# A change to a kernel

A Trainium2 kernel in raw Bass. Each change is traced through the code before it is run; then its result is given, and at the end why.

## The inputs

From the reference program:

~~~python
kernel_name = 'mk_gnn_preln_d4_gnn_r16_04ef42'
~~~

The reference program's inputs, by name, type and shape:

~~~text
x: float32 [3125, 64]
src: int32 [100000]
dst: int32 [100000]
edge_attr_64: float32 [100000, 64]
L0_gnn_Wl: float32 [64, 64]
L0_gnn_Wr: float32 [64, 64]
L0_gnn_att: float32 [1, 4, 16]
L0_gnn_W1: float32 [64, 128]
L0_gnn_b1: float32 [64]
L0_gnn_W2: float32 [64, 64]
L0_gnn_b2: float32 [64]
L1_gnn_W1: float32 [192, 64]
L1_gnn_b1: float32 [64]
L1_gnn_W2: float32 [192, 64]
L1_gnn_b2: float32 [64]
L2_gnn_W: float32 [64, 128]
L2_gnn_b: float32 [64]
L3_gnn_W_att: float32 [64, 512]
L3_gnn_att_src: float32 [8, 64]
L3_gnn_att_dst: float32 [8, 64]
L3_gnn_bias_att: float32 [64]
L3_gnn_W1: float32 [64, 128]
L3_gnn_b1: float32 [128]
L3_gnn_W2: float32 [128, 64]
L3_gnn_b2: float32 [64]
L3_gnn_ln1_g: float32 [64]
L3_gnn_ln1_b: float32 [64]
L3_gnn_ln2_g: float32 [64]
L3_gnn_ln2_b: float32 [64]
~~~

## The kernel

This version passes the check below. Parts that the changes do not touch are left out, as marked.

~~~python
import concourse.bass as bass
from concourse import mybir
from contextlib import ExitStack
import numpy as np
N, D, E = 3125, 64, 100000
P = 128
NC = -(-N // P)
NF = N // P
NR = N - NF * P
NP = NC * P
EP = P
EC = 784
# ... lines 13 to 29 left out
SWL = 1 << LL
NGB = GT * P // P
KEYEND = (NC << 19) | 4095
RP, RB, RK = 216, 8, 4
RH = RB // 2
TB = RB * RK
NBL = RP // RB
NB0, NB3 = 2 * NBL, NBL
# ... lines 38 to 43 left out
H0, H3 = 4, 8
# ... lines 45 to 58 left out
GROUPS, ADDS = NBS + OVB * BT // 4, NC + OVB * BT // 4
TURNS = (NBS + OVB) // 4
KP = 14
NCW = NC + NC % 2
ULR = (0, 4, 9, 13, 18, 22, 26)
# ... lines 64 to 69 stand in the diff
assert CELLS + E // TE + 3 * (NC - 1) <= NTL <= SLOTS and NOV <= 512 and E + TE <= P * SWL
def build(nc, t, out):
    F, I, U, BF = mybir.dt.float32, mybir.dt.int32, mybir.dt.uint32, mybir.dt.bfloat16
    ALU, ACT, AX = mybir.AluOpType, mybir.ActivationFunctionType, mybir.AxisListType.X
    ctx = ExitStack()
    with ctx:
# ... lines 76 to 83 left out
        lin = nc.dram_tensor("lin_dram", (2, P * SWL), F).ap()
# ... lines 85 to 88 left out
        rows3 = nc.dram_tensor("rows3_dram", (P * RP + P + 1, W3), F).ap()
# ... lines 90 to 135 left out
        V3f = V3[:].rearrange("p t h d -> p (t h d)")
# ... lines 137 to 152 left out
        vdum = sb("vdum", [1, 4])
# ... lines 154 to 171 left out
        rend_u = sb("rend_u", [P, 3, NC], U)
# ... lines 173 to 200 left out
        X = sb("X", [P, NC, D])
        Hn = sb("Hn", [P, NC, D])
        M = sb("M", [P, NC * H3])
        AS = sb("AS", [P, NC, 2 * H3])
        b1c0 = sb("b1c0", [D, 1]); b1c3 = sb("b1c3", [2 * D, 1])
# ... lines 206 to 208 left out
        nbr_r = sb("nbr_r", [P, NC, D])
        deg = sb("deg", [P, NC])
# ... lines 211 to 220 left out
        T = area(6, 2)
        XC = arena2[:, 3328:3328 + NC * D].rearrange("p (c d) -> p c d", d=D)
        SQ = arena2[:, 3328 + NC * D:3328 + 2 * NC * D].rearrange("p (c d) -> p c d", d=D)
        T2 = area(4, 2)
        TT = [OHXf[:, q * 512:(q + 1) * 512] for q in range(2)]
        TB3 = arena[:, 0:NC * (D + H3)].rearrange("p (c d) -> p c d", d=D + H3)
        OUTN = XC
# ... lines 228 to 232 left out
        ST0 = V3f[:, 2176:2176 + 2 * (D + H0) * RB].rearrange("p (q x) -> p q x", q=2)
        V0 = V3f[:, 0:TB * (D + H0)].rearrange("p (t h e) -> p t h e", h=H0, e=D // H0 + 1)
# ... lines 235 to 237 left out
        TL0 = V3f[:, 0:2 * W0].rearrange("p (l w) -> p l w", l=2)
        F0 = V3f[:, 144:144 + 2 * W0].rearrange("p (l w) -> p l w", l=2)
        MR0 = V3f[:, 288:288 + 2 * (D + H0)].rearrange("p (l x) -> p l x", l=2)
        CX0 = [V3f[0:D + H0, 512 + 256 * k:768 + 256 * k] for k in range(6)]
        G3 = arena[:, 0:4 * TB * (D + H3)].rearrange("p (r t d) -> p r t d", r=4, d=D + H3)
        V3r = [OHXf[:, 0:4096], arena2[:, 1400:5496], OHXf[:, 4096:8192]]
        OW3 = arena2[:, 0:4 * RB * H3].rearrange("p (r f d) -> p r f d", r=4, d=H3)
# ... lines 245 to 250 stand in the diff
        FC0 = arena2[:, 320:320 + 4 * H0].rearrange("p (k l h) -> p k l h", k=2, l=2)
        FC3 = arena2[:, 1200:1200 + 2 * H3].rearrange("p (k h) -> p k h", k=2)
        Y8 = arena2[:, 1240:1240 + H3]
        CY3 = [OHXf[0:H3, 4640 + 128 * k:4768 + 128 * k] for k in range(6)]
# ... lines 255 to 262 left out
        F1 = sb("F1", [D, 2 * D]); F2 = sb("F2", [2 * D, D])
        attb = sb("attb", [P, D])
        bias = sb("bias", [P, 5, D])
        lnb = sb("lnb", [P, 5, D])
        acc = pst("acc", [P, 4 * 512])
        pw = pst("pw", [P, 1024])
        accw, pu = pw[:, 0:512], pw[:, 512:1024]
        pt = pst("pt", [P, 1024])
        pairs_ps, attb_ps = pt[:, 512:512 + P // 2], pt[:, 512 + P // 2:512 + P // 2 + D]
# ... lines 272 to 277 stand in the diff
        class Heads:
            def __init__(self, x, H, width, G, OW, SO, table, before):
                self.x, self.H, self.width, self.G, self.OW, self.SO, self.table = x, H, width, G, OW, SO, table
                self.run = table - H
# ... lines 282 to 284 left out
            def runs(self, q):
                return RUNS[:, q, 0:self.H * RB].rearrange("p (h f) -> p f h", f=RB)
        heads0 = Heads("a", H0, D, G0, OW0, [SO0[:, 0], SO0[:, 1]], W0, 0)
        heads3 = Heads("d", H3, H3, G3, OW3, SO3, W3, NB0)
# ... lines 289 to 295 stand in the diff
        S = {x: sem("s_" + x) for x in names}
        attr_v = t["edge_attr_64"][0:EF * EP, :].rearrange("(p j) d -> p j d", p=EP)
        attr_x = t["edge_attr_64"][EF * EP:E, :].rearrange("(p j) d -> p j d", j=1)
        block = ctx.enter_context(nc.Block())
# ... lines 300 to 309 left out
        def after(eng, which, val):
            if not (isinstance(val, int) and val <= 0):
                eng.wait_ge(which, val)
# ... lines 313 to 327 left out
        def spans(eng, n, ahead, step, cut=4, between=None):
            def at(i, t):
                step(lambda d: Group(i, t + d) if not (isinstance(i, int) and 4 * i + t + d >= n) else None)
# ... lines 331 to 382 left out
        def sort_part(g):
            rest = len(edge_sort) - SORT_FRONT
# ... lines 385 to 417 left out
        def _(sp):
# ... lines 419 to 422 left out
            sp.dma_start(X[:, 0:NF, :], t["x"][0:NF * P, :].rearrange("(c p) d -> p c d", p=P)).then_inc(S["xin"], 16)
            sp.dma_start(X[0:NR, NF, :], t["x"][NF * P:N, :]).then_inc(S["xin"], 16)
# ... lines 425 to 436 left out
            sp.dma_start(F1[:], t["L3_gnn_W1"]).then_inc(S["wts"], 16)
            sp.dma_start(F2[:], t["L3_gnn_W2"]).then_inc(S["wts"], 16)
            sp.dma_start(attb[:], t["L0_gnn_att"].rearrange("o h d -> o (h d)").to_broadcast([P, D])).then_inc(S["wts"], 16)
            for k, name in enumerate(("L0_gnn_b2", "L1_gnn_b1", "L1_gnn_b2", "L2_gnn_b", "L3_gnn_b2")):
                sp.dma_start(bias[:, k, :], t[name].unsqueeze(0).to_broadcast([P, D])).then_inc(S["wts"], 16)
            for k, name in enumerate(("L3_gnn_bias_att", "L3_gnn_ln1_g", "L3_gnn_ln1_b", "L3_gnn_ln2_g", "L3_gnn_ln2_b")):
                sp.dma_start(lnb[:, k, :], t[name].unsqueeze(0).to_broadcast([P, D])).then_inc(S["wts"], 16)
            sp.dma_start(b1c0[:], t["L0_gnn_b1"].unsqueeze(1)).then_inc(S["wts"], 16)
            sp.dma_start(b1c3[:], t["L3_gnn_b1"].unsqueeze(1)).then_inc(S["wts"], 16)
# ... lines 446 to 476 left out
            for k, (first, rest) in enumerate(((cw[5][:, 0:NC], masks[0][0:1]), (cw[4][:, 0:NC], masks[1][0:1]))):
                sp.dma_start(cells[k, 0:CELLS].rearrange("(d j) -> d j", j=NC), first).then_inc(S["tbs"], 16)
                sp.dma_start(cells[k:k + 1, CELLS:NTL], rest).then_inc(S["tbs"], 16)
# ... lines 480 to 483 left out
            for l in range(2):
                sp.wait_ge(S["sorted"], l + 1)
                sp.dma_start(lin[l].rearrange("(p x) -> p x", p=P), SBL[l_at]).then_inc(S["lnd"], 16)
                sp.wait_ge(S["lnd"], 16 * (l + 1))
                sp.dma_start(LB[:, l, :], lin[l][0:P * RP * RK].rearrange("(p x) -> p x", p=P)).then_inc(S["lbi"], 16)
# ... lines 489 to 542 left out
            for r in range(3):
                def cells_in(a):
                    if isinstance(a.g, int) and a.g < 4:
                        after(sp, S["cmm"], (r - 1) * GROUPS + NBS + 4 * (OVB - 3 + a.g) if r else 0)
                    else:
                        sp.wait_ge(S["cmm"], r * GROUPS + a.g - 3)
                    if r == 0 and isinstance(a.g, int) and a.g == 0:
# ... lines 550 to 555 left out
                def rest_in(a):
                    early = isinstance(a.g, int) and a.g < 4
                    sp.wait_ge(S["cmm"], r * GROUPS + (NBS - 3 + a.g if early else NBS - 12 + a.g * 4))
# ... lines 559 to 565 left out
            rows3v = rows3[0:P * RP, :].rearrange("(p f) w -> p (f w)", p=P)
# ... lines 567 to 574 left out
                    sp.dma_start(rows3v[:, bass.ds(a.g * (RB * W3) + q * RH * W3, RH * W3)], SO3[q].rearrange("p f w -> p (f w)")
                                 ).then_inc(S[f"dwr{q}"], 16)
            spans(sp, NB3, 3, serve3)
            for q in range(2):
# ... lines 579 to 587 stand in the diff
            gp.iota(pidx_i[:, 7:8], [[0, 1]], base=0, channel_multiplier=1).then_inc(S["pix"], 1)
            gp.iota(ramp_i, [[1, NOV]], base=0, channel_multiplier=0).then_inc(S["pix"], 1)
            gp.memset(ones[:], 1.0).then_inc(S["const"], 1)
            gp.memset(zrow[:], 0.0).then_inc(S["const"], 1)
            gp.memset(pdum[:], 0.0).then_inc(S["pd"], 1)
            gp.memset(X[:], 0.0).then_inc(S["x"], 1)
# ... lines 594 to 612 left out
            def scatter_recs(i, q):
                last = isinstance(i, int) and i == SG - 1 and q == 1
                gp.wait_ge(S[f"attr{q}"], (i + 1 + last) * 16)
                hold(S["recst"], (2 * i + q + 1) * 2, i * 2 + q + 1)
                for k in range(GT):
                    gp.indirect_dma_start(rec[:, :], bass.IndirectOffsetOnAxis(ap=rowst[:, q, k:k + 1], axis=0),
# ... lines 619 to 626 left out
            def row_of(ap):
                return bass.IndirectOffsetOnAxis(ap=ap, axis=0)
# ... lines 629 to 631 left out
            for l in range(2):
                for c in range(NC):
                    gp.indirect_dma_start(own0[:, :], row_of(rst_u[:, l, c:c + 1]), GL[:, c, :], None).then_inc(S["osc"], 16)
            held_for(S["tb"], 3 * 16)
            held_for(S["nfr"], 2)
            for l in range(2):
                gp.indirect_dma_start(ps[:, l, :], None, tabl[:, :], row_of(nfi[:, l:l + 1])).then_inc(S["psg"], 16)
            def gather_keys():
# ... lines 640 to 642 left out
                for k in range(NKB):
                    n = P if k < NKB - 1 else LASTP
                    gp.indirect_dma_start(TK[0:n, k * TE:(k + 1) * TE], None, windows, row_of(place[0:n, k:k + 1].bitcast(U))).then_inc(S["tkg"], 16)
            def gather(hd, n, table, taken):
                x = hd.x
                def rows(a):
                    taken(a)
                    hold(S[f"meta{a.r}"], hd.loads(a) * 16, held[0] + a.g)
                    for j in range(TB):
                        gp.indirect_dma_start(hd.G[:, a.r, j, :], None, table[:, :], row_of(jst[:, a.r, j:j + 1])).then_inc(S[f"rows{a.r}"], 16)
# ... lines 653 to 664 left out
            def taken0(a):
                after(gp, S["av"], a.g - 3)
# ... lines 667 to 669 left out
            for l in range(2):
                gp.indirect_dma_start(F0[:, l, :], None, rows0[:, :], row_of(fidx[:, l:l + 1])).then_inc(S["afg"], 16)
            held_for(S["afd"], 1)
            for l in range(2):
                gp.indirect_dma_start(rows0[:, :], row_of(fidx[:, l:l + 1]), F0[:, l, :], None).then_inc(S["afs"], 16)
            held_for(S["afs"], 2 * 16)
            for c in range(NC):
                for l in range(2):
                    gp.indirect_dma_start(E0[:, l, c, :], None, rows0[:, :], row_of(rend_u[:, l, c:c + 1])
                                          ).then_inc(S["aeg" if c < FIRST else "aeh"], 16)
            held_for(S["tsrc"], 6)
            for c in range(NC):
                gp.indirect_dma_start(own3[:, :], row_of(rst_u[:, 2, c:c + 1]), AS[:, c, H3:2 * H3], None).then_inc(S["dosc"], 16)
            held_for(S["tb"], 5 * 16)
            gp.indirect_dma_start(ps[:, 0, 0:H3], None, tabd[:, :], row_of(nfi[:, 0:1])).then_inc(S["dpsg"], 16)
            def taken3(a):
                after(gp, S["dvd"], RH * (a.g - 3))
                after(gp, S["dva"], RH * (a.g - 3))
            gather(heads3, NB3, tab[1], taken3)
            for q in range(2):
                held_for(S[f"dwr{q}"], 16 * NB3)
            gp.indirect_dma_start(F3, None, rows3[:, :], row_of(fidx[:, 2:3])).then_inc(S["dfg"], 16)
            held_for(S["dfd"], 1)
# ... lines 693 to 699 stand in the diff
            ntc, nln = [0], [0]
            def transposed(K, dst=None, frm=pt, part=range(-(-NC // 4))):
                for b in part:
                    m = min(4, NC - 4 * b) * P
                    act.wait_ge(S["tp"], ntc[0] + 1)
                    bank = (ntc[0] % 2) * 512
                    A.copy((T if dst is None else dst)[0:K, b * 512:b * 512 + m], frm[0:K, bank:bank + m]).then_inc(S["tc"], 1)
                    ntc[0] += 1
            def sqrt_(cs=slice(0, NC)):
                nln[0] += 1
                act.wait_ge(S["lnv"], nln[0])
                A.activation(st[:, 2, cs], st[:, 1, cs], ACT.Sqrt).then_inc(S["lns"], 1)
            def ff_up(n0, func, K, b1, part=range(8)):
                for g in part:
                    act.wait_ge(S["up"], n0 + g + 1)
                    A.activation(T2[0:K, g * 400:(g + 1) * 400], (pu, accw)[g % 2][0:K, 0:400], func, bias=b1[:]).then_inc(S["upc"], 1)
            sqrt_()
            act.wait_ge(S["wtp"], 1)
            A.copy(WT[0:D, :, :], pt[0:D, 0:5 * D].rearrange("p (k d) -> p k d", d=D)).then_inc(S["wtc"], 1)
            for k in (2, 4):
                A.copy(WT[D:2 * D, k, :], pt[D:2 * D, k * D:(k + 1) * D]).then_inc(S["wtc"], 1)
            transposed(D, TH)
            act.wait_ge(S["rows"], 1)
            def stage(i, q):
                after(act, S[f"scat{q}"], i * 16 * GT)
                c = bass.ds((i * 2 + q) * GT, GT)
                if isinstance(i, int) and i == SG - 1 and q == 1:
# ... lines 727 to 730 left out
                nc.scalar.copy(recst[:, q, :, D:D + 1], lof[0][:, c].unsqueeze(2)).then_inc(S["recst"], 1)
                nc.scalar.copy(rowst[:, q, :], rowidx[:, c]).then_inc(S["recst"], 1)
# ... lines 733 to 745 left out
            def exponentials(x, bufs, done=0):
                for k, buf in enumerate(bufs):
                    act.wait_ge(S[x + "cx"], done + k + 1)
                    A.activation(buf, buf, ACT.Exp).then_inc(S[x + "cb"], 1)
# ... lines 750 to 752 left out
            def weights0(a):
# ... lines 754 to 756 left out
                A.activation(dc[:, a.q, 0, 0:H0], dc[:, a.q, 0, 0:H0], ACT.Exp).then_inc(S["ax"], 1)
                act.wait_ge(S["ae"], 2 * a.g + 2)
                A.activation(wexp_ps, ew[:, a.q, 0:TB * H0].rearrange("p (t h o) -> p t h o", h=H0, o=1), ACT.Exp).then_inc(S["ax"], 1)
# ... lines 760 to 763 left out
                for c in units_of(a):
                    act.wait_ge(S["mmm"], c.u + 1)
                    after(act, S[f"mo{c.slot}"], c.turn * 16)
                    A.copy(mst[:, c.slot, :], unit_bank(c.slot)).then_inc(S["mev"], 1)
# ... lines 768 to 773 left out
                after(act, S[f"awr{a.q}"], a.turn2 * 16)
                A.copy(SO0[:, a.q, :, D + H0:], RUNS[:, a.q, 0:H0 * RB].rearrange("p (h f) -> p f h", f=RB)).then_inc(S["aso"], 1)
                A.copy(SO0[:, a.q, :, 0:D + H0], ST0[:, a.q].rearrange("p (x f) -> p f x", f=RB)).then_inc(S["aso"], 1)
            first_attention(act, weights0)
            exponentials("a", [CX0[1], CX0[2], FC0])
            transposed(D, NRT, pw)
            exponentials("a", [FX0[:, :, 0:FIRST]], 3)
            transposed(2 * D, part=range(FIRST // 4))
            ff_up(0, ACT.Gelu, D, b1c0, range(FIRST * P // 400))
            exponentials("a", [FX0[:, :, FIRST:NC]], 4)
            transposed(2 * D, part=range(FIRST // 4, -(-NC // 4)))
            ff_up(0, ACT.Gelu, D, b1c0, range(FIRST * P // 400, 8))
            sqrt_()
            transposed(2 * D)
            transposed(2 * D)
            sqrt_()
            transposed(2 * D)
            sqrt_()
            transposed(D)
            def weights3(a):
                act.wait_ge(S["de"], 2 * a.g + 1)
                A.activation(dc[:, a.q], dc[:, a.q], ACT.Exp).then_inc(S["dx"], 1)
                act.wait_ge(S["de"], 2 * a.g + 2)
                A.activation(ew[:, a.q], ew[:, a.q], ACT.Exp).then_inc(S["dx"], 1)
                act.wait_ge(S["dx"], 2 * a.g + 2)
                for f in range(RH):
                    slot_taken3(act, a, f)
                    for k in range(8 - VA, 8):
                        t = f * 8 + k
                        for h in range(H3):
                            last = A.activation(V3r[vslot[f]][:, (k * H3 + h) * D:(k * H3 + h + 1) * D], G3[:, a.r, t, 0:D], ACT.Copy,
# ... lines 805 to 820 stand in the diff
            n = [0]
            def link(ins):
                n[0] += 1
                ins.then_inc(S["v"], 1)
                v.wait_ge(S["v"], n[0])
# ... lines 826 to 835 left out
            def centred(src, cs=slice(0, NC)):
                link(V.tensor_reduce(st[:, 0, cs], src, AX, ALU.add))
                link(V.tensor_scalar(st[:, 0, cs], st[:, 0, cs], 1.0 / D, None, ALU.mult))
                link(V.tensor_tensor(XC[:, cs], src, over(st[:, 0], cs), ALU.subtract))
            def variance(cs=slice(0, NC)):
                link(V.tensor_tensor(SQ[:, cs], XC[:, cs], XC[:, cs], ALU.mult))
                link(V.tensor_reduce(st[:, 1, cs], SQ[:, cs], AX, ALU.add))
                V.tensor_scalar(st[:, 1, cs], st[:, 1, cs], 1.0 / D, EPS, ALU.mult, ALU.add).then_inc(S["lnv"], 1)
            def scaled(cs=slice(0, NC)):
                nln[0] += 1
                v.wait_ge(S["lns"], nln[0])
                link(V.reciprocal(st[:, 3, cs], st[:, 2, cs]))
                link(V.tensor_tensor(XC[:, cs], XC[:, cs], over(st[:, 3], cs), ALU.mult))
            def gained(dst, g, b, cs=slice(0, NC)):
                shape = [P, cs.stop - cs.start, D]
                link(V.tensor_tensor(XC[:, cs], XC[:, cs], lnb[:, g, :].unsqueeze(1).to_broadcast(shape), ALU.mult))
                link(V.tensor_tensor(dst, XC[:, cs], lnb[:, b, :].unsqueeze(1).to_broadcast(shape), ALU.add))
            def norm(dst, src):
                centred(src)
                variance()
                scaled()
                link(V.tensor_scalar(dst, XC, 0.0, None, ALU.max))
            acc_n = acc[:, 0:NC * D].rearrange("p (c d) -> p c d", d=D)
# ... lines 859 to 874 left out
            V.memset(vdum[:, 0:1], 0.0).then_inc(S["ev"], 1)
            for b in range(NC):
                V.tensor_scalar(mask[b % 2], bkf[0], float(b), 0.0, ALU.is_equal, ALU.add, accum_out=cnt[:, b:b + 1]).then_inc(S["cnt"], 1)
# ... lines 878 to 883 left out
            V.tensor_scalar(t128, ones[0:NC, 0:EP], tcol[:, 0:1], float(GT * P), ALU.mult, ALU.mult).then_inc(S["tcol"], 1)
# ... lines 885 to 896 left out
            V.tensor_scalar(ctab[:, :], accw[0:1, 0:NG], float(NC - 1), None, ALU.min).then_inc(S["ctab"], 1)
# ... lines 898 to 922 left out
            V.tensor_scalar(rowidx[:, EF + 2:EF + 3], pidx_i[:, 7:8], float(P * (NTS + 2)), None, ALU.add).then_inc(S["rows"], 1)
            v.wait_ge(S["lin"], 1)
            V.tensor_copy(GL, acc_n).then_inc(S["tsrc"], 1)
            v.wait_ge(S["tsrc"], 1)
            V.memset(vdum[:, 0:1], 0.0).then_inc(S["ev"], 1)
# ... lines 928 to 935 left out
            def degree_ones(i, q):
                after(v, S["dgm"], i * 2 + q - 1)
                part = [0]
                def ones_of(o, values, wide, a, n):
# ... lines 940 to 943 left out
                    v.wait_ge(S["dg"], i * 12 + q * 6 + part[0])
# ... lines 945 to 956 left out
            v.wait_ge(S["lin"], 2)
# ... lines 958 to 965 left out
            quo, rest = lcol[:, 250:300], lcol[:, 300:350]
# ... lines 967 to 1055 left out
            def overflow_tables():
# ... lines 1057 to 1065 left out
                V.memset(vdum[:, 2:3], 0.0).then_inc(S["pre"], 1)
# ... lines 1067 to 1071 left out
            at, turned, banks = [0], [0], [0]
            def compare(bufs, dist, size):
                src, dst = bufs[at[0]], bufs[1 - at[0]]
                beside_sort()
                def halves(buf, lo, step):
# ... lines 1077 to 1080 left out
                if size is None:
                    V.tensor_tensor(halves(dst, 0, 0), halves(src, 0, 0), halves(src, 1, 0), ALU.min).then_inc(S["v"], 1)
                    n[0] += 1
                    v.wait_ge(S["v"], n[0])
                    V.tensor_tensor(halves(dst, 1, 0), halves(src, 0, 0), halves(src, 1, 0), ALU.max).then_inc(S["v"], 1)
# ... lines 1086 to 1098 left out
            def turn_over(bufs, m=None):
                V.memset(vdum[:, 0:1], 0.0).then_inc(S["srt"], 1)
# ... lines 1101 to 1121 left out
            for l in range(2):
# ... lines 1123 to 1135 left out
                V.memset(vdum[:, 0:1], 0.0).then_inc(S["srt"], 1)
                V.memset(vdum[:, 1:2], 0.0).then_inc(S["sorted"], 1)
            node, again, whole_, first_ = [lcol[:, 400 + RP * k:400 + RP * (k + 1)] for k in range(4)]
            for l in range(2):
# ... lines 1140 to 1158 left out
                V.memset(vdum[:, 2:3], 0.0).then_inc(S["met"], 1)
# ... lines 1160 to 1179 left out
            V.memset(vdum[:, 0:1], 0.0).then_inc(S["mlb"], 1)
# ... lines 1181 to 1198 left out
            V.memset(vdum[:, 1:2], 0.0).then_inc(S["cb"], 1)
# ... lines 1200 to 1206 left out
            def sort_more(a):
# ... lines 1208 to 1210 left out
                if a.g == SORTED_IN - 1:
                    assert at[0] == l_at
                    V.memset(vdum[:, 1:2], 0.0).then_inc(S["sorted"], 1)
            def units_ready():
# ... lines 1215 to 1219 left out
                V.tensor_scalar(o, o, cell14[0:LASTP, NKB - 1:NKB], None, ALU.subtract).then_inc(S["sub"], 1)
                for part in range(3):
                    v.wait_ge(S["sub"], 2 * part + 2)
# ... lines 1223 to 1229 left out
                    v.wait_ge(S["sub"], 2 * part + 3)
# ... lines 1231 to 1242 left out
            V.memset(vdum[:, 1:2], 0.0).then_inc(S["cb"], 1)
            def scores(hd, a, st, summed):
# ... lines 1245 to 1255 left out
                own = own_ps if H == H0 else OW[:, a.r]
# ... lines 1257 to 1277 left out
                V.tensor_tensor(dc[:, a.q, 1:RB, 0:H], dc[:, a.q, 1:RB, 0:H], run[:, 1:RB], ALU.subtract).then_inc(S[x + "e"], 1)
                if H == H3:
                    after(v, S["dva"], RH * (a.g - 1))
                V.tensor_tensor(ew[:, a.q, 0:TB * H].rearrange("p (f k h) -> p f k h", k=RK, h=H), sc[:, 0:TB * H].rearrange("p (f k h) -> p f k h", k=RK, h=H),
                                hd.runs(a.q).unsqueeze(2).to_broadcast([P, RB, RK, H]), ALU.subtract).then_inc(S[x + "e"], 1)
# ... lines 1283 to 1358 left out
            def exponential(x, k):
                V.memset(vdum[:, 3:4], 0.0).then_inc(S[x + "cx"], 1)
                v.wait_ge(S[x + "cb"], k)
# ... lines 1362 to 1373 left out
            V.memset(vdum[:, 3:4], 0.0).then_inc(S["act"], 1)
# ... lines 1375 to 1385 left out
            V.memset(vdum[:, 3:4], 0.0).then_inc(S["act"], 1)
# ... lines 1387 to 1396 left out
            for l in range(2):
                fv = F0[:, l, 0:w0]
                byh = lambda u: u.rearrange("p (h e) -> p h e", h=H0)
# ... lines 1400 to 1403 left out
            def bias_of(k):
                return bias[:, k, :].unsqueeze(1).to_broadcast([P, NC, D])
            v.wait_ge(S["lin"], 3)
            V.tensor_tensor(NBW[0], acc_n, bias_of(1), ALU.add).then_inc(S["act"], 1)
            v.wait_ge(S["act"], 3)
            link(V.tensor_tensor(X[:], X[:], bias_of(0), ALU.add))
            v.wait_ge(S["lin"], 4)
# ... lines 1411 to 1415 left out
            for k, cs in enumerate((slice(0, FIRST), slice(FIRST, NC))):
                n_ = cs.stop - cs.start
                v.wait_ge(S["aeg" if k == 0 else "aeh"], 2 * n_ * 16)
# ... lines 1419 to 1422 left out
                for l in range(2):
                    ev = E0[:, l, cs, 0:w0].rearrange("p c (h e) -> p c h e", h=H0)
# ... lines 1425 to 1428 left out
                for h in range(H0):
# ... lines 1430 to 1433 left out
                    else:
                        ins.then_inc(S["ev"], 1)
            v.wait_ge(S["lin"], 5)
            link(V.tensor_tensor(X[:], X[:], acc_n, ALU.add))
            def split_rows():
# ... lines 1439 to 1441 left out
                V.tensor_tensor(hspv[:, :, 2, :], SQ, hspv[:, :, 1, :], ALU.subtract).then_inc(S["tsrc"], 1)
            norm(Hn[:], X[:])
            split_rows()
            for r in range(3):
                link(V.tensor_copy(CAT[:, :, 0:D], Hn[:]))
                def take_chunk(a):
                    if a.t % 2:
                        v.wait_ge(S["cmm"], r * GROUPS + a.g + 1)
                        V.tensor_copy(SUM3[:, bass.ds(a.i * (6 * D) + (a.t // 2) * (3 * D), 3 * D)], group_sum(a.t // 2)).then_inc(S["cadd"], 1)
                quads(v, NBS, take_chunk)
                def add_group(a):
                    chunks = nc.values_load_multi_w_load_instructions(
                        itab[0:1, bass.ds(a.g * (BT // 4), BT // 4)], engines=[mybir.EngineType.DVE], min_val=0, max_val=NC - 1,
                        skip_runtime_bounds_check_because="the table is capped at the last chunk")[1]
                    for g in range(BT // 4):
                        done = a.g * (BT // 4) + g
                        o = SUM3[:, bass.ds(chunks[g] * (3 * D), 3 * D)]
                        v.wait_ge(S["cmm"], r * GROUPS + NBS + done + 1)
                        v.wait_ge(S["cadd"], r * ADDS + NC + done)
                        V.tensor_tensor(o, o, group_sum(g), ALU.add).then_inc(S["cadd"], 1)
                flat(OVB, add_group)
                v.wait_ge(S["cadd"], (r + 1) * ADDS)
# ... lines 1464 to 1467 left out
                V.memset(vdum[:, 0:1], 0.0).then_inc(S["ev"], 1)
                v.wait_ge(S["lin"], 6 + r)
# ... lines 1470 to 1482 left out
            V.memset(vdum[:, 0:1], 0.0).then_inc(S["ev"], 1)
            v.wait_ge(S["lin"], 9)
# ... lines 1485 to 1487 left out
            Mv = M[:].rearrange("p (c h) -> p c h", h=H3)
# ... lines 1489 to 1493 left out
            def states3(c, st, pair):
                for f in (2 * pair, 2 * pair + 1):
                    half, row = f // RH, f % RH
                    if row == 0:
                        after(v, S[f"dwr{half}"], c.g * 16)
# ... lines 1499 to 1501 left out
                    byh = lambda u: u[:, 0:H3 * D].rearrange("p (h d) -> p h d", h=H3)
                    st(V.tensor_tensor(byh(o), byh(before), dc[:, c.q, f].unsqueeze(2).to_broadcast([P, H3, D]), ALU.mult), wait=False)
# ... lines 1504 to 1526 left out
            def block3(a, c):
                if a:
                    st = Steps(v, "dc", 22, a.g)
                    def summed(own):
                        scv = sc[:].rearrange("p (f k h) -> p f k h", k=RK, h=H3)
# ... lines 1532 to 1537 stand in the diff
                    st(V.tensor_reduce(rden_[:, a.q].rearrange("p (f h) -> p f h", h=H3), ew[:, a.q].rearrange("p (f k h) -> p f h k", k=RK, h=H3),
                                       AX, ALU.add))
                sums = Steps(v, "ds", 24, c.g) if c else None
                for pair in range(RH):
                    if c:
# ... lines 1543 to 1547 left out
            blocks(v, NB3, block3)
            v.wait_ge(S["dtl"], 16)
            link(V.tensor_copy(MR3.rearrange("p (h d) -> p h d", h=H3), TL3[:, 520:528].unsqueeze(2).to_broadcast([P, H3, D])))
            V.memset(vdum[:, 3:4], 0.0).then_inc(S["dct"], 1)
            v.wait_ge(S["dcp"], 1)
            Xm, d_, b_, X_, CT, resets = CX3
            Ym, dy, by_, Y_, CTY, CMY = CY3
            link(V.tensor_copy(resets.rearrange("p (j n) -> p j n", n=P), rmc[:, 0:P].unsqueeze(1).to_broadcast([P, 4, P])))
            carried(acc[:, 512:1024], None, resets, Xm, d_, b_, X_, 1)
            exponential("d", 1)
            exponential("d", 2)
            carried(acc[0:H3, 1024 + P:1024 + 2 * P], None, rmc[0:H3, 0:P], Ym, dy, by_, Y_, 1)
            exponential("d", 3)
            exponential("d", 4)
# ... lines 1562 to 1570 left out
            V.memset(vdum[:, 3:4], 0.0).then_inc(S["dct"], 1)
            v.wait_ge(S["dcp"], 2)
            v.wait_ge(S["dfg"], 16)
            Cv, Cd, CMv = pt[:, 0:512], pt[:, 512:520], pt[:, 520:528]
# ... lines 1575 to 1577 left out
            link(V.tensor_tensor(FC3[:, 0], FM, Mn, ALU.subtract))
            link(V.tensor_tensor(FC3[:, 1], CMv, Mn, ALU.subtract))
            exponential("d", 5)
            byh = lambda u: u.rearrange("p (h d) -> p h d", h=H3)
            wideh = lambda k: FC3[:, k].unsqueeze(2).to_broadcast([P, H3, D])
            link(V.tensor_tensor(byh(F3[:, 0:512]), byh(F3[:, 0:512]), wideh(0), ALU.mult))
            link(V.tensor_tensor(byh(MR3), byh(Cv), wideh(1), ALU.mult))
            link(V.tensor_tensor(F3[:, 0:512], F3[:, 0:512], MR3, ALU.add))
            link(V.tensor_tensor(F3[:, 512:520], F3[:, 512:520], FC3[:, 0], ALU.mult))
# ... lines 1587 to 1630 stand in the diff
            pe.wait_ge(S["wts"], 16 * 29)
            at = 0
            for k, wd in enumerate((D, D, 2 * D, D, 2 * D)):
                last = nc.tensor.transpose(pt[0:wd, k * D:(k + 1) * D], wraw[:, at:at + wd], ident[0:D, 0:D])
# ... lines 1635 to 1637 left out
            ntp, nln, nup = [0], [0], [0]
            def transposes(src, K, into=pt, part=range(-(-NC // 4))):
                for b in part:
                    if ntp[0] >= 2:
                        pe.wait_ge(S["tc"], ntp[0] - 1)
                    bank = (ntp[0] % 2) * 512
                    for j in range(min(4, NC - 4 * b)):
                        last = nc.tensor.transpose(into[0:K, bank + j * P:bank + (j + 1) * P], src[:, 4 * b + j, :], ident[:])
                    last.then_inc(S["tp"], 1)
                    ntp[0] += 1
            def product(parts, width, chunks=range(NC)):
                pe.wait_ge(S["tc"], ntp[0])
                for c in chunks:
                    o = acc[:, c * width:(c + 1) * width]
                    for n, (TL, K, R) in enumerate(parts):
                        last = nc.tensor.matmul(o, TL[0:K, c * P:(c + 1) * P], R, start=n == 0, stop=n == len(parts) - 1)
                last.then_inc(S["lin"], 1)
            def hidden(W, K, n0, part=range(8)):
                pe.wait_ge(S["tc"], ntp[0])
                for g in part:
                    if g >= 2:
                        pe.wait_ge(S["upc"], n0 + g - 1)
                    nc.tensor.matmul((pu, accw)[g % 2][0:W.shape[1], 0:400], W, T[0:K, g * 400:(g + 1) * 400],
                                     start=True, stop=True).then_inc(S["up"], 1)
                if part[-1] == 7:
                    pe.wait_ge(S["upc"], n0 + 8)
# ... lines 1664 to 1668 left out
            def zero_accw():
                nc.tensor.matmul(accw[:, :], zrow[0:1, 0:P], zrow[0:1, :], start=True, stop=True, skip_group_check=True)
            pe.wait_ge(S["ev"], 1)
# ... lines 1672 to 1675 left out
            nc.tensor.matmul(pu[0:NC, 0:1], cnt[:], ones[0:EP, 0:1], start=True, stop=True).then_inc(S["tot"], 1)
# ... lines 1677 to 1681 left out
            nc.tensor.matmul(pu[0:EP, 64:64 + NC], t128, tri[0:NC, 0:NC], start=False, stop=True).then_inc(S["tot"], 1)
            pe.wait_ge(S["tcol"], 2)
            nc.tensor.matmul(accw[0:1, 0:NG], ones[0:NC, 0:1], gmat, start=True, stop=True).then_inc(S["tot"], 1)
            pe.wait_ge(S["ev"], 2)
# ... lines 1686 to 1705 left out
            for j in range(NC + 1):
                pe.wait_ge(S["ovk"], j + 1)
                nc.tensor.matmul(acc[0:1, 1536:1536 + NOV], cw[8][:, j:j + 1], masks[j % 2], start=j == 0, stop=j == NC)
                nc.tensor.matmul(pt[0:1, 512:512 + NOV], cw[9][:, j:j + 1], masks[j % 2], start=j == 0, stop=j == NC).then_inc(S["ovm"], 1)
# ... lines 1710 to 1738 left out
            def units_turned():
                pe.wait_ge(S["sub"], 1)
                for part in range(3):
                    if part:
                        pe.wait_ge(S["sub"], 2 * part + 1)
# ... lines 1744 to 1785 left out
            pe.wait_ge(S["ev"], 3)
            transposes(CAT, 2 * D, part=range(FIRST // 4))
            hidden(WT[:, 2, :], 2 * D, 0, range(FIRST * P // 400))
            pe.wait_ge(S["ev"], 4)
# ... lines 1790 to 1792 left out
            for r in range(3):
                pe.wait_ge(S["tsrc"], 3 + r)
                def cells_mm(a):
# ... lines 1796 to 1803 left out
                    last.then_inc(S["cmm"], 1)
                quads(pe, NBS, cells_mm)
                def rest_mm(a):
# ... lines 1807 to 1811 left out
                    for g in range(BT // 4):
                        done = a.g * (BT // 4) + g
                        pe.wait_ge(S["cadd"], r * ADDS + NC + (max(done - 3, 0) if isinstance(done, int) else done - 3))
# ... lines 1815 to 1817 left out
                        last.then_inc(S["cmm"], 1)
                flat(OVB, rest_mm)
                pe.wait_ge(S["ev"], 5 + r)
                transposes(CAT, 2 * D)
                product([(T, 2 * D, W1a[:, r, :] if r < 2 else WT[:, 4, :])], D)
            pe.wait_ge(S["ev"], 8)
            transposes(Hn[:], D)
            product([(T, D, Asd[:].rearrange("p s h -> p (s h)"))], 2 * H3)
            def sums3(a):
                for f in range(RH):
                    pe.wait_ge(S["dvd"], RH * a.g + f + 1)
                    pe.wait_ge(S["dva"], RH * a.g + f + 1)
                    after(pe, S["dpb"], RB * (a.g - 1) + 2 * f + 2)
# ... lines 1831 to 1835 left out
            quads(pe, NB3, sums3)
# ... lines 1837 to 1843 left out
            for j in range(4):
                nc.tensor.transpose(pt[:, j * P:(j + 1) * P], CX3[4][:, j * P:(j + 1) * P], ident[:])
            nc.tensor.transpose(pt[:, 512:520], CY3[4], ident[0:H3, 0:H3])
            nc.tensor.transpose(pt[:, 520:528], CY3[5], ident[0:H3, 0:H3]).then_inc(S["dcp"], 1)
            for c in range(NC + 1):
                if c < NC:
                    pe.wait_ge(S["fac"], c + 1)
                    if c >= 2:
                        pe.wait_ge(S["ftc"], c - 1)
                    for j in range(4):
                        last = nc.tensor.transpose(pt[:, (c % 2) * 512 + j * P:(c % 2) * 512 + (j + 1) * P],
                                                   E3[:, c, j * P:(j + 1) * P], ident[:])
                    last.then_inc(S["ftp"], 1)
                if c:
                    pe.wait_ge(S["ftc"], c)
                    for j in range(4):
# ... lines 1860 to 1869 stand in the diff
        'L3_gnn_ln2_g', 'L3_gnn_ln2_b']
def kernel(**inputs):
    import numpy as _np
    import concourse.bacc as _bacc
# ... lines 1874 to 1885 left out
~~~

## The check

Each version is built for the chip and then run in the instruction-level simulator with its race detector on. The run must end, and the outputs must be finite and agree with the reference within bounds. A version can fail by a data race, a semaphore race, a deadlock, NaN or inf, wrong values, a read of memory that it has not written, or a refusal by the build. The simulator fills memory that was never written with NaN and refuses most reads of bytes that still belong to an earlier tile.

## Change 1, to the kernel above

~~~diff
--- before.py
+++ after.py
@@ -64,6 +64,8 @@
 LAST = NB0 - 6
 FIRST = 16
 SORTED_IN, SORT_FRONT = 8, 104
+ENDS = (slice(0, 8), slice(8, 16), slice(16, NC))
+UP3 = list(enumerate([(k * 512, k * 512 + 512) for k in range(4)] + [(2048 + k * 384, 2432 + k * 384) for k in range(3)]))
 UNITS_AT, KEYS_AT = SORTED_IN + 6, SORTED_IN + 4
 assert LAST % 4 == 0 and 2 * LAST + ULR[-1] == NG and SORTED_IN % 4 == 0
 assert (NBS + OVB) % 4 == 0 and NBS % 4 == 2
@@ -245,6 +247,8 @@
         SO3 = [V3f[:, 0:RH * W3].rearrange("p (f w) -> p f w", w=W3), arena[:, 9216:9216 + RH * W3].rearrange("p (f w) -> p f w", w=W3)]
         E3 = arena[:, 0:NC * W3].rearrange("p (c w) -> p c w", w=W3)
         FX3 = arena2[:, 0:4 * NC * H3].rearrange("p (k c h) -> p k c h", k=4, h=H3)
+        OWN3 = V3f[:, 0:4096].rearrange("p (b h d) -> p b h d", h=H3, d=D)
+        XB = nbr_r
         TL3, F3 = OHXf[:, 0:W3], OHXf[:, W3:2 * W3]
         MR3 = OHXf[:, 1056:1056 + 512]
         CX3 = [OHXf[:, 1568 + 512 * k:2080 + 512 * k] for k in range(6)]
@@ -272,6 +276,8 @@
         own_ps = pt[:, 0:RB * D].rearrange("p (f d) -> p f d", d=D)
         wexp_ps = pt[:, 0:TB * H0].rearrange("p (t h o) -> p t h o", h=H0, o=1)
         half_x = (D + H0) // 2
+        own_end = pu.rearrange("p (h d) -> p h d", d=D)
+        FP3 = accw.rearrange("p (k x) -> p k x", k=2)[:, :, 0:NC * H3].rearrange("p k (c h) -> p k c h", h=H3)
         sums_ps = [pt[:, k:k + half_x * RB] for k in (TB * H0, 1024 - half_x * RB)]
         def unit_bank(slot):
             return (accw, pu)[slot % 2]
@@ -289,7 +295,7 @@
         names = """iota const pix zf keys x xin filz wts wtp wtc cnt tot tcol lt ctab rows blank fill recst attr0 attr1 scat0 scat1
             dg dgm rpf rpm rst srt stp sorted lnd lbi met mtd nfr mlb mlm cb osc psg psw tsrc tb
             moh mmm mev mo0 mo1 mo2 mo3 ovz pre ovk ovm tbs idx tkg sub rld0 rld1 rld2 rld3 roh rmm v ev lin lnv lns tp tc up upc pd
-            aeh deh ml0 ml1 ml2 ml3 cmm cadd fac ftp ftc fmm xp out
+            aeh deh dei fow fsr ml0 ml1 ml2 ml3 cmm cadd fac ftp ftc fmm xp out
             ac aow ae ax av ars asc aso awr0 awr1 atl acx acb act acp afg afd afs aeg
             dc ds dow de dx dvd dva dsm dpb dso dwr0 dwr1 dtl dcx dcb dct dcp dfg dfd dfs deg dosc dpsg""".split()
         names += [f"{k}{r}" for k in ("meta", "rows", "owns") for r in range(4)]
@@ -579,9 +585,11 @@
                 sp.wait_ge(S[f"dwr{q}"], 16 * NB3)
             sp.dma_start(TL3, rows3[0:P * RP, :].rearrange("(p f) w -> p f w", p=P)[:, RP - 1, :]).then_inc(S["dtl"], 16)
             sp.wait_ge(S["xp"], 1)
-            sp.dma_start(out[0:NF * P, :].rearrange("(c p) d -> p c d", p=P), OUTN[:, 0:NF, :]).then_inc(S["out"], 16)
+            sp.dma_start(out[0:16 * P, :].rearrange("(c p) d -> p c d", p=P), OUTN[:, 0:16, :]).then_inc(S["out"], 16)
+            sp.wait_ge(S["xp"], 2)
+            sp.dma_start(out[16 * P:NF * P, :].rearrange("(c p) d -> p c d", p=P), OUTN[:, 16:NF, :]).then_inc(S["out"], 16)
             sp.dma_start(out[NF * P:N, :], OUTN[0:NR, NF, :]).then_inc(S["out"], 16)
-            sp.wait_ge(S["out"], 32)
+            sp.wait_ge(S["out"], 48)
         @block.gpsimd
         def _(gp):
             gp.iota(iota_i[:], [[1, P]], base=0, channel_multiplier=0).then_inc(S["iota"], 1)
@@ -693,7 +701,14 @@
             gp.indirect_dma_start(rows3[:, :], row_of(fidx[:, 2:3]), F3, None).then_inc(S["dfs"], 16)
             held_for(S["dfs"], 16)
             for c in range(NC):
-                gp.indirect_dma_start(E3[:, c, :], None, rows3[:, :], row_of(rend_u[:, 2, c:c + 1])).then_inc(S["deg" if c < FIRST else "deh"], 16)
+                gp.indirect_dma_start(E3[:, c, :], None, rows3[:, :], row_of(rend_u[:, 2, c:c + 1])
+                                      ).then_inc(S["deg" if c < ENDS[0].stop else "deh" if c < ENDS[1].stop else "dei"], 16)
+            for k, cs in enumerate(ENDS[1:]):
+                gp.wait_ge(S["fsr"], k + 1)
+                for c in range(cs.start, cs.stop):
+                    after(gp, S["fac"], c - 7 if c - 8 >= ENDS[1].start else 0)
+                    gp.tensor_tensor(OWN3[:, c % 8], Hn[:, c, :].unsqueeze(1).to_broadcast([P, H3, D]),
+                                     FX3[:, 1, c].unsqueeze(2).to_broadcast([P, H3, D]), ALU.mult).then_inc(S["fow"], 1)
         @block.scalar
         def _(act):
             A = nc.scalar
@@ -805,16 +820,28 @@
                                                 scale=ew[:, a.q, t * H3 + h:t * H3 + h + 1])
                     last.then_inc(S["dva"], 1)
             quads(act, NB3, weights3)
-            exponentials("d", [CX3[1], CX3[2], CY3[1], CY3[2], FC3, FX3[:, 0:2, 0:FIRST], FX3[:, 0:2, FIRST:NC]])
-            for c in range(NC):
-                act.wait_ge(S["ftp"], c + 1)
-                if c >= 2:
-                    act.wait_ge(S["fmm"], c - 1)
-                A.copy(TT[c % 2], pt[:, (c % 2) * 512:(c % 2) * 512 + 512]).then_inc(S["ftc"], 1)
-            sqrt_()
-            transposed(D)
-            ff_up(8, ACT.Relu, 2 * D, b1c3)
-            sqrt_()
+            exponentials("d", [CX3[1], CX3[2], CY3[1], CY3[2], FC3])
+            def turned(chunks):
+                for c in chunks:
+                    act.wait_ge(S["ftp"], c + 1)
+                    if c >= 2:
+                        act.wait_ge(S["fmm"], c - 1)
+                    A.copy(TT[c % 2], pt[:, (c % 2) * 512:(c % 2) * 512 + 512]).then_inc(S["ftc"], 1)
+            for k, chunks in enumerate((range(0, 4), range(4, 12), range(12, NC))):
+                exponentials("d", [FX3[:, 0:2, ENDS[k]]], 5 + k)
+                turned(chunks)
+            sqrt_(slice(0, 16))
+            transposed(D, part=range(0, 4))
+            sqrt_(slice(16, NC))
+            def rest_up(part):
+                for g, (a, e) in part:
+                    act.wait_ge(S["up"], 8 + g + 1)
+                    A.activation(T2[:, a:e], (pu, accw)[g % 2][:, 0:e - a], ACT.Relu, bias=b1c3[:]).then_inc(S["upc"], 1)
+            rest_up(UP3[0:4])
+            transposed(D, part=range(4, 7))
+            rest_up(UP3[4:7])
+            for cs in (slice(0, 16), slice(16, NC)):
+                sqrt_(cs)
         @block.vector
         def _(v):
             V = nc.vector
@@ -1532,6 +1559,8 @@
                         st(V.tensor_tensor(scv, G3[:, a.r, :, D:].rearrange("p (f k) h -> p f k h", k=RK),
                                            own.unsqueeze(2).to_broadcast([P, RB, RK, H3]), ALU.add))
                         st(V.scalar_tensor_tensor(sc[:], sc[:], SLOPE, sc[:], ALU.mult, ALU.max))
+                    if isinstance(a.g, int) and a.g == NB3 - 1:
+                        link(V.tensor_tensor(XB[:], Hn[:], lnb[:, 0, :].unsqueeze(1).to_broadcast([P, NC, D]), ALU.add))
                     scores(heads3, a, st, summed)
                 if a:
                     v.wait_ge(S["dx"], 2 * a.g + 2)
@@ -1587,44 +1616,69 @@
             link(V.tensor_tensor(Y8, Cd, FC3[:, 1], ALU.mult))
             link(V.tensor_tensor(F3[:, 512:520], F3[:, 512:520], Y8, ALU.add))
             V.tensor_copy(FM, Mn).then_inc(S["dfd"], 1)
-            fe, fs, Mx, dn = [FX3[:, k] for k in range(4)]
-            for k, cs in enumerate((slice(0, FIRST), slice(FIRST, NC))):
+            Mx, dn = FX3[:, 2], FX3[:, 3]
+            def weights_begun(k):
+                cs = ENDS[k]
+                v.wait_ge(S[("deg", "deh", "dei")[k]], (cs.stop - cs.start) * 16)
+                link(V.tensor_tensor(Mx[:, cs], E3[:, cs, 520:528], Mv[:, cs], ALU.max))
+                link(V.tensor_tensor(FX3[:, 0, cs], E3[:, cs, 520:528], Mx[:, cs], ALU.subtract))
+                link(V.tensor_tensor(FX3[:, 1, cs], Mv[:, cs], Mx[:, cs], ALU.subtract))
+                V.memset(vdum[:, 3:4], 0.0).then_inc(S["dcx"], 1)
+            def weights_done(k):
+                cs = ENDS[k]
+                v.wait_ge(S["dcb"], 6 + k)
+                link(V.tensor_tensor(dn[:, cs], E3[:, cs, 512:520], FX3[:, 0, cs], ALU.mult))
+                link(V.tensor_tensor(dn[:, cs], dn[:, cs], FX3[:, 1, cs], ALU.add))
+                link(V.tensor_scalar(dn[:, cs], dn[:, cs], 1e-16, float(H3), ALU.add, ALU.mult))
+                link(V.reciprocal(dn[:, cs], dn[:, cs]))
+                link(V.tensor_tensor(FP3[:, 0, cs], dn[:, cs], FX3[:, 0, cs], ALU.mult))
+                if k == 0:
+                    link(V.tensor_tensor(FP3[:, 1, cs], dn[:, cs], FX3[:, 1, cs], ALU.mult))
+                else:
+                    V.tensor_tensor(FX3[:, 1, cs], dn[:, cs], FX3[:, 1, cs], ALU.mult).then_inc(S["fsr"], 1)
+            def combined(c):
+                o = byh(E3[:, c, 0:512])
+                link(V.tensor_tensor(o, o, FP3[:, 0, c].unsqueeze(2).to_broadcast([P, H3, D]), ALU.mult))
+                if c < ENDS[0].stop:
+                    link(V.tensor_tensor(own_end, Hn[:, c, :].unsqueeze(1).to_broadcast([P, H3, D]), FP3[:, 1, c].unsqueeze(2).to_broadcast([P, H3, D]), ALU.mult))
+                    V.tensor_tensor(o, o, own_end, ALU.add).then_inc(S["fac"], 1)
+                else:
+                    v.wait_ge(S["fow"], c - ENDS[1].start + 1)
+                    V.tensor_tensor(o, o, OWN3[:, c % 8], ALU.add).then_inc(S["fac"], 1)
+                v.wait_ge(S["fac"], c + 1)
+            weights_begun(0)
+            weights_done(0)
+            for c in range(0, 4):
+                combined(c)
+            weights_begun(1)
+            combined(4)
+            weights_done(1)
+            for c in range(5, 12):
+                combined(c)
+            weights_begun(2)
+            combined(12)
+            weights_done(2)
+            for c in range(13, NC):
+                combined(c)
+            halves = (slice(0, 16), slice(16, NC))
+            for cs in halves:
+                v.wait_ge(S["fmm"], cs.stop)
+                link(V.tensor_tensor(Hn[:, cs, :], XB[:, cs, :], acc_n[:, cs], ALU.add))
+                centred(Hn[:, cs, :], cs)
+                variance(cs)
+                scaled(cs)
+                gained(Hn[:, cs, :], 1, 2, cs)
+                V.memset(vdum[:, 0:1] if cs.start == 0 else vdum[:, 1:2], 0.0).then_inc(S["ev"], 1)
+            for k, cs in enumerate(halves):
                 n_ = cs.stop - cs.start
-                v.wait_ge(S["deg" if k == 0 else "deh"], n_ * 16)
-                link(V.tensor_tensor(Mx[:, cs], E3[:, cs, 520:528], Mv[:, cs], ALU.max))
-                link(V.tensor_tensor(fe[:, cs], E3[:, cs, 520:528], Mx[:, cs], ALU.subtract))
-                link(V.tensor_tensor(fs[:, cs], Mv[:, cs], Mx[:, cs], ALU.subtract))
-                exponential("d", 6 + k)
-                link(V.tensor_tensor(dn[:, cs], E3[:, cs, 512:520], fe[:, cs], ALU.mult))
-                link(V.tensor_tensor(dn[:, cs], dn[:, cs], fs[:, cs], ALU.add))
-                link(V.tensor_scalar(dn[:, cs], dn[:, cs], 1e-16, None, ALU.add))
-                link(V.reciprocal(dn[:, cs], dn[:, cs]))
-                link(V.tensor_scalar(dn[:, cs], dn[:, cs], 1.0 / H3, None, ALU.mult))
-                link(V.tensor_tensor(fe[:, cs], fe[:, cs], dn[:, cs], ALU.mult))
-                link(V.tensor_tensor(fs[:, cs], fs[:, cs], dn[:, cs], ALU.mult))
-                for c in range(cs.start, cs.stop):
-                    o = byh(E3[:, c, 0:512])
-                    own = byh(V3f[:, 2112 + (c % 2) * 512:2112 + (c % 2) * 512 + 512])
-                    link(V.tensor_tensor(o, o, fe[:, c].unsqueeze(2).to_broadcast([P, H3, D]), ALU.mult))
-                    link(V.tensor_tensor(own, Hn[:, c, :].unsqueeze(1).to_broadcast([P, H3, D]), fs[:, c].unsqueeze(2).to_broadcast([P, H3, D]), ALU.mult))
-                    V.tensor_tensor(o, o, own, ALU.add).then_inc(S["fac"], 1)
-                    v.wait_ge(S["fac"], c + 1)
-            v.wait_ge(S["fmm"], NC)
-            link(V.tensor_tensor(Hn[:], Hn[:], acc_n, ALU.add))
-            link(V.tensor_tensor(Hn[:], Hn[:], lnb[:, 0, :].unsqueeze(1).to_broadcast([P, NC, D]), ALU.add))
-            centred(Hn[:])
-            variance()
-            scaled()
-            gained(Hn[:], 1, 2)
-            V.memset(vdum[:, 0:1], 0.0).then_inc(S["ev"], 1)
-            link(V.tensor_tensor(XC, Hn[:], bias_of(4), ALU.add))
-            v.wait_ge(S["lin"], 10)
-            link(V.tensor_tensor(Hn[:], XC, acc_n, ALU.add))
-            centred(Hn[:])
-            variance()
-            scaled()
-            gained(Hn[:], 3, 4)
-            V.tensor_tensor(OUTN, X[:], Hn[:], ALU.add).then_inc(S["xp"], 1)
+                link(V.tensor_tensor(XC[:, cs], Hn[:, cs, :], bias[:, 4, :].unsqueeze(1).to_broadcast([P, n_, D]), ALU.add))
+                v.wait_ge(S["lin"], 9 + k + 1)
+                link(V.tensor_tensor(Hn[:, cs, :], XC[:, cs], acc_n[:, cs], ALU.add))
+                centred(Hn[:, cs, :], cs)
+                variance(cs)
+                scaled(cs)
+                gained(Hn[:, cs, :], 3, 4, cs)
+                V.tensor_tensor(OUTN[:, cs], X[:, cs, :], Hn[:, cs, :], ALU.add).then_inc(S["xp"], 1)
         @block.tensor
         def _(pe):
             pe.wait_ge(S["const"], 5)
@@ -1860,10 +1914,22 @@
                         last = nc.tensor.matmul(acc[:, (c - 1) * D:c * D], TT[(c - 1) % 2][:, j * P:(j + 1) * P], Wp[:, j, :],
                                                 start=j == 0, stop=j == 3)
                     last.then_inc(S["fmm"], 1)
-            pe.wait_ge(S["ev"], 9)
-            transposes(Hn[:], D)
-            hidden(F1[:], D, 8)
-            product([(T2, 2 * D, F2[:])], D)
+            pe.wait_ge(S["ev"], 8 + 1)
+            transposes(Hn[:], D, part=range(0, 4))
+            def rest(part):
+                pe.wait_ge(S["tc"], ntp[0])
+                for g, (a, e) in part:
+                    if g >= 2:
+                        pe.wait_ge(S["upc"], 8 + g - 1)
+                    nc.tensor.matmul((pu, accw)[g % 2][:, 0:e - a], F1[:], T[0:D, a:e], start=True, stop=True).then_inc(S["up"], 1)
+            rest(UP3[0:4])
+            pe.wait_ge(S["ev"], 8 + 2)
+            transposes(Hn[:], D, part=range(4, 7))
+            pe.wait_ge(S["upc"], 8 + 4)
+            product([(T2, 2 * D, F2[:])], D, range(0, 16))
+            rest(UP3[4:7])
+            pe.wait_ge(S["upc"], 8 + 7)
+            product([(T2, 2 * D, F2[:])], D, range(16, NC))
 _INS = ['x', 'src', 'dst', 'edge_attr_64', 'L0_gnn_Wl', 'L0_gnn_Wr', 'L0_gnn_att', 'L0_gnn_W1', 'L0_gnn_b1', 'L0_gnn_W2', 'L0_gnn_b2',
         'L1_gnn_W1', 'L1_gnn_b1', 'L1_gnn_W2', 'L1_gnn_b2', 'L2_gnn_W', 'L2_gnn_b', 'L3_gnn_W_att', 'L3_gnn_att_src',
         'L3_gnn_att_dst', 'L3_gnn_bias_att', 'L3_gnn_W1', 'L3_gnn_b1', 'L3_gnn_W2', 'L3_gnn_b2', 'L3_gnn_ln1_g', 'L3_gnn_ln1_b',
~~~

### Trace

1. Hunks in order.
 - Constants: `ENDS` = chunks 0–7, 8–15, 16–24 (NC = 25). `UP3` = four 512-wide and three 384-wide spans.
 - Views: `OWN3` on V3f[0:4096], `XB = nbr_r`.
 - PSUM views: `own_end` on `pu`, `FP3` on `accw`.
 - Semaphores `dei fow fsr`.
 - SP: the output leaves in three DMAs, `out` 48, `xp` 1 and 2.
 - GpSimd: E3 gathers split over three semaphores, plus 17 `tensor_tensor` into OWN3.
 - ScalarE: exponentials 6–8, `turned`, split `sqrt_`, `transposed`, `rest_up`.
 - VectorE: `XB` precomputed, then `weights_begun/done`, `combined` and half-wise norms.
 - TensorE: tail in two halves with `rest`.

2. Views. `UP3`: 4·512 = 2048, 2048 + 3·384 = 3200 = 25·128, so T and T2 columns are covered once. `FP3`: 512 splits into 2×256, of which 25·8 = 200 are used. `own_end` is 8·64 = 512 floats, one bank. OWN3 needs V3f to be 4096 wide; V3's allocation line is left out. Its axes are "p t h d" and its layer 3 siblings in `V3r` are 4096 wide (8·8·64), which agrees.

3. Does E3 arrive before it is read? Gathers raise `deg` 8 times, `deh` 8, `dei` 9. `weights_begun(k)` waits `(cs.stop - cs.start) * 16` = 128, 128, 144. These are full totals, as the Trainium skill's DMA page requires. It closes.

4. Exponential handshake. `exponentials("d", ...)` takes five buffers, then `done` = 5, 6, 7, waiting `dcx` 6, 7, 8. VectorE raises `dcx` by a memset after linked subtractions and waits `dcb` 6, 7, 8 in `weights_done`. The memset of vdum[3:4] for k+1 follows the wait on `dcb` 6+k, so it is ordered behind the previous one.

5. Can the interleaving deadlock? ScalarE runs chunks 0–3 before exponential 7. VectorE produces `fac` 4, then `dcx` 7, then `combined(4)`, then waits `dcb` 7. Chunk 3 needs `ftp` 4 (from `fac` 4) and `fmm` 2, and `fmm` 2 comes in TensorE's trip c = 2 after `ftc` 2. No edge needs `fac` 5 or more. At the second split ScalarE needs `ftp` 12, so `fac` 12, while VectorE has issued through chunk 11 before `dcx` 8. `combined(12)` before `weights_done(2)` needs `fow` 5, which GpSimd gives on `fsr` 1. It does not hang.

6. OWN3 ring. GpSimd emits c = 8..24, raising `fow` 1..17; `combined(c)` waits `c - 8 + 1`. Chunk 16 reuses slot 0: `after(gp, S["fac"], c - 7 ...)` = 9, meaning chunk 8's add has finished. Chunk 24: `fac` 17, meaning chunk 16. The `tensor_tensor` writing FX3[:, 1, cs] itself raises `fsr`, and GpSimd waits 1 then 2. All operands are SBUF; none is PSUM, which GpSimd cannot touch.

7. Who last held V3f[0:4096]? SO3[0] occupies 0:2112 and is read by output DMAs; GpSimd passed `held_for(S[f"dwr{q}"], 16 * NB3)` before the gathers. VectorE's own writes precede `fsr`. Later users in unseen lines cannot be judged.

8. `XB`: is the last block's index a Python integer? NB3 = 27, so block 26, in an incomplete quad, must be unrolled. The body of `blocks` is left out. `XB` reads Hn and `lnb[:, 0]`, both settled, through `link`. Hn next changes after the norms begin. Other uses of nbr_r in layer 3 are not printed.

9. PSUM operands. `own_end = Hn * FP3` has one PSUM input and writes PSUM fp32; `o + own_end` has one PSUM input; `o * FP3` one. No instruction takes two, which the PSUM page of the Trainium skill says reads the second as zeros. During `combined`, TensorE writes pt and acc and ScalarE reads pt, so pw's two banks belong to VectorE.
 FP3[:, 1] is written for chunks 0–7 only and read only for c < 8.
 TensorE reuses `pu`/`accw` in `rest`, after `ev` 9, which VectorE raises after `combined(24)` finished. Closed.

10. Half-wise reads of acc. Chunks 0–15 are columns 0–1023, banks 0 and 1; chunks 16–24 are banks 2 and 3. VectorE waits `fmm` 16 and reads banks 0–1 while TensorE may still write banks 2–3. `product(..., range(0, 16))` rewrites banks 0–1 after `ev` 10, past the first-half read. The second product writes banks 2–3 while VectorE reads banks 0–1 after `lin` 10. No bank is shared.

11. Is Hn's first half overwritten too early? GpSimd reads Hn chunks 8–24; `combined(24)` waited for `fow` 17, so all reads ended. TensorE reads E3, not Hn, in that loop. Its transposes of Hn start at `ev` 9 and `ev` 10, each after that half's linked `gained`. In the second VectorE loop, half 0 of Hn is rewritten after `lin` 10, long after its transposes.

12. T over E3. If T lies in arena over late E3 chunks, ScalarE's copy waits `tp`, raised after TensorE's last matmul over E3 and TT; matmuls end in program order by the skill's account. VectorE finished E3 before `ev` 9.
 Can SQ meet T2? The left-out `area` does not show, but ScalarE writes T2 only after `sqrt_(slice(16, NC))`, which follows the second SQ reduction. SQ for output half 0 is 4928:5952; half 1 starts after `lin` 11, when T2 has been read. For T, `area(6, 2)` in 1600-column units starts at 9600, beyond SQ's end 6528.

13. Tail counts. `up` and `upc` start at 8. `rest(UP3[0:4])`: g = 2 waits `upc` 9, g = 3 waits 10; g = 4, 5, 6 wait 11, 12, 13, the reader of the same bank. ScalarE waits `up` 9..15. Its order is sqrt 0:16, transposes 0–3, sqrt 16:25, up 0–3, transposes 4–6, up 4–6, two sqrts. VectorE's second norm needs only `fmm` 25 and that second sqrt, so `ev` 10 comes before TensorE needs it. `lnv`/`lns` gain four each with matching slices. `product` waits `tc` for 7 more copies, which ScalarE does before up 4–6. `lin` is 10, then 11, as `9 + k + 1` asks.

14. Output. `xp` 1 releases columns 0–15, `xp` 2 the rest; the second half writes XC[:, 16:25] only, so DMA reads are not disturbed. Three DMAs make 48. Rows 0–2047, 2048–3071, 3072–3124 cover N = 3125.

15. Values. `(x + 1e-16) * 8`, reciprocal, equals the old two-step scaling; FP3[:, 0] and the own weight carry the same product. 128-partition `T2` and `b1c3` agree with K = 2D.

16. Weighing. No printed line gives a fault. The riskiest new access is the OWN3 ring, closed by `after(gp, S["fac"], c - 7 ...)` and `v.wait_ge(S["fow"], ...)`; what remains open is V3f's width and nbr_r's other uses, in left-out lines. The forecast is that it passes.

Verdict before the run: it passes the check (chance of passing: 81 in 100).

### Result

The version passed the check. It also gave the right result on a Trainium2 chip.

## Why change 1 passed

A near version failed with a data race:

~~~text
PsumBankConflict: PSUM bank conflict (core 0): PE WRITE(acc) and the earlier DVE READ(acc) both use PSUM bank 1, partitions 0-31, and nothing orders them: the earlier instruction is DVE instruction #6926 and engine PE is only synchronized with DVE instructions through #6924.
Prior Instruction I-24657 : DVE TensorTensor wait:S[s_lin]>=10 out=[dt.float32@Hn_set:[[1600, 128], [1, 1024]]] in=[dt.float32@arena2_set+3328:[[6628, 128], [1, 1024]], dt.float32@acc_set:[[2048, 128], [1, 1024]]] op=AluOpType.add  update:S[s_v]++1
[cut]
~~~

From that version to this one:

~~~diff
--- before.py
+++ after.py
@@ -66,4 +66,5 @@
 SORTED_IN, SORT_FRONT = 8, 104
 ENDS = (slice(0, 8), slice(8, 16), slice(16, NC))
+UP3 = list(enumerate([(k * 512, k * 512 + 512) for k in range(4)] + [(2048 + k * 384, 2432 + k * 384) for k in range(3)]))
 UNITS_AT, KEYS_AT = SORTED_IN + 6, SORTED_IN + 4
 assert LAST % 4 == 0 and 2 * LAST + ULR[-1] == NG and SORTED_IN % 4 == 0
@@ -833,7 +834,11 @@
             transposed(D, part=range(0, 4))
             sqrt_(slice(16, NC))
-            ff_up(8, ACT.Relu, 2 * D, b1c3, range(5))
+            def rest_up(part):
+                for g, (a, e) in part:
+                    act.wait_ge(S["up"], 8 + g + 1)
+                    A.activation(T2[:, a:e], (pu, accw)[g % 2][:, 0:e - a], ACT.Relu, bias=b1c3[:]).then_inc(S["upc"], 1)
+            rest_up(UP3[0:4])
             transposed(D, part=range(4, 7))
-            ff_up(8, ACT.Relu, 2 * D, b1c3, range(5, 8))
+            rest_up(UP3[4:7])
             for cs in (slice(0, 16), slice(16, NC)):
                 sqrt_(cs)
@@ -1912,11 +1917,18 @@
             pe.wait_ge(S["ev"], 8 + 1)
             transposes(Hn[:], D, part=range(0, 4))
-            hidden(F1[:], D, 8, range(5))
+            def rest(part):
+                pe.wait_ge(S["tc"], ntp[0])
+                for g, (a, e) in part:
+                    if g >= 2:
+                        pe.wait_ge(S["upc"], 8 + g - 1)
+                    nc.tensor.matmul((pu, accw)[g % 2][:, 0:e - a], F1[:], T[0:D, a:e], start=True, stop=True).then_inc(S["up"], 1)
+            rest(UP3[0:4])
             pe.wait_ge(S["ev"], 8 + 2)
             transposes(Hn[:], D, part=range(4, 7))
-            pe.wait_ge(S["upc"], 8 + 5)
-            product([(T2, 2 * D, F2[:])], D, range(0, 15))
-            hidden(F1[:], D, 8, range(5, 8))
-            product([(T2, 2 * D, F2[:])], D, range(15, NC))
+            pe.wait_ge(S["upc"], 8 + 4)
+            product([(T2, 2 * D, F2[:])], D, range(0, 16))
+            rest(UP3[4:7])
+            pe.wait_ge(S["upc"], 8 + 7)
+            product([(T2, 2 * D, F2[:])], D, range(16, NC))
 _INS = ['x', 'src', 'dst', 'edge_attr_64', 'L0_gnn_Wl', 'L0_gnn_Wr', 'L0_gnn_att', 'L0_gnn_W1', 'L0_gnn_b1', 'L0_gnn_W2', 'L0_gnn_b2',
         'L1_gnn_W1', 'L1_gnn_b1', 'L1_gnn_W2', 'L1_gnn_b2', 'L2_gnn_W', 'L2_gnn_b', 'L3_gnn_W_att', 'L3_gnn_att_src',
~~~

The tightest place is `acc` in the last stage, where TensorE writes the second half of the last product while VectorE may read the first half. Nothing makes TensorE wait for that read, so the two halves must share no PSUM bank.

`product([(T2, 2 * D, F2[:])], D, range(0, 16))` writes columns 0 to 1023, exactly banks 0 and 1 at 512 fp32 each. VectorE's `acc_n[:, cs]` under `slice(0, 16)` reads the same 1024 columns after `lin` 10. `range(16, NC)` starts at column 1024, bank 2.

In the near version the cut was `range(0, 15)`, since five 400-wide groups give 2000 columns of T2, short of the 2048 that 16 chunks need. Its second product started at chunk 15, columns 960 to 1023, inside bank 1. The message's VectorE add waits `S[s_lin]>=10` and reads `[1, 1024]` of `acc`; it names PE's write and bank 1, and the only chunk which that version's TensorE still writes into bank 1 after `lin` 10 is chunk 15. That add also took in chunk 15 before its product (consequence not run). `UP3`'s four 512-wide spans reach 2048 and allow the cut at 16.

The deciding rule, that two engines may not access one bank and quadrant at once, is in the message and the PSUM skill page.

The trace in hindsight. The forecast was right. Step 10 decided it: "banks 0 and 1" for chunks 0–15 and "banks 2 and 3" for the rest recount correctly, 16·64 = 1024. It did not say how near the cut is: one chunk lower breaks it. 

Steps 2, 7, 8 and 12 leaned on left-out lines: V3f's width, later users of V3f, the body of `blocks` and other uses of nbr_r, and `area`, whose 1600-column unit in step 12 is a guess. The message gives `arena2`, which holds SQ, rows of 6628 columns, so a start at 9600 cannot lie in it, and step 12's comparison of 9600 with SQ's end settles nothing. The pass settles these for this version in the simulator: no race, bad bound or wrong value came from them. The right result on the chip agrees, though one run there does not prove an order.

To carry over. When a PSUM accumulator is split between a writing engine and a reading engine, convert the chunk where each side cuts into columns and check that both cuts fall on the same 512-fp32 bank edge, unless a wait orders the two.
